# Spacing out the GpSimd indirect scatters and gathers with scratch memsets

A Trainium2 kernel in raw Bass, reviewed for correctness before it was run.

## The reference

~~~python
import numpy as np
import jax
import jax.numpy as jnp
def _softmax(x, axis=-1):
    return jax.nn.softmax(x, axis=axis)
def _gelu(x):
    return jax.nn.gelu(x, approximate=True)
def _silu(x):
    return jax.nn.silu(x)
def _sigmoid(x):
    return jax.nn.sigmoid(x)
def _layernorm(x, axis=-1, eps=1e-05):
    m = jnp.mean(x, axis=axis, keepdims=True)
    v = jnp.var(x, axis=axis, keepdims=True)
    return (x - m) / jnp.sqrt(v + eps)
def _scatter_add(tgt, idx, src, axis=0):
    return tgt.at[idx].add(src)
def _segment_sum(src, seg, n):
    return jax.ops.segment_sum(src, seg, n)
kernel_name = 'mk_vit_tower_d1_tok_img256_r4_34f72c'
def setup_inputs(seed: int=0):
    np.random.seed(seed)
    _w = jnp.asarray
    def _rec_inputs():
        import jax
        import jax.numpy as jnp
        _rk = jax.random.key(seed)
        x = -0.000392918 + 0.999932 * jax.random.normal(jax.random.fold_in(_rk, 1), (16, 1, 128, 512), jnp.float32)
        return x
    x = _rec_inputs()
    def _L0_tok_setup():
        import jax, jax.numpy as jnp
        import numpy as np
        PATCH = 8
        EMBED = 64
        N_MELS = 128
        N_FRAMES = 512
        BATCH = 64
        NUM_PATCHES = N_MELS // PATCH * (N_FRAMES // PATCH)
        key = jax.random.key(seed)
        k1, k2, k3, k4 = jax.random.split(key, 4)
        x = jax.random.normal(k1, (BATCH, 1, N_MELS, N_FRAMES), dtype=jnp.float32)
        W = jax.random.normal(k2, (EMBED, PATCH * PATCH), dtype=jnp.float32) * (1.0 / np.sqrt(PATCH * PATCH))
        b = jax.random.normal(k3, (EMBED,), dtype=jnp.float32) * 0.01
        pos_embed = jax.random.normal(k4, (1, NUM_PATCHES, EMBED), dtype=jnp.float32) * 0.02
        return {'x': x, 'W': W, 'b': b, 'pos_embed': pos_embed}
    _L0_tok_all = _L0_tok_setup()
    _L0_tok_in = {k: v for k, v in _L0_tok_all.items() if k in ('W', 'b', 'pos_embed')}
    del _L0_tok_all
    def _L0_attn_setup():
        import jax, jax.numpy as jnp
        import numpy as np
        IN_C = 64
        KEY_C = 64
        VAL_C = 64
        HEADS = 8
        key = jax.random.key(seed)
        ks = jax.random.split(key, 9)
        s = 0.02
        return {'x': jax.random.normal(ks[0], (4, 2048, IN_C), dtype=jnp.float32), 'Wk': jax.random.normal(ks[1], (KEY_C, IN_C), dtype=jnp.float32) * s, 'bk': jax.random.normal(ks[2], (KEY_C,), dtype=jnp.float32) * s, 'Wq': jax.random.normal(ks[3], (KEY_C, IN_C), dtype=jnp.float32) * s, 'bq': jax.random.normal(ks[4], (KEY_C,), dtype=jnp.float32) * s, 'Wv': jax.random.normal(ks[5], (VAL_C, IN_C), dtype=jnp.float32) * s, 'bv': jax.random.normal(ks[6], (VAL_C,), dtype=jnp.float32) * s, 'Wr': jax.random.normal(ks[7], (IN_C, VAL_C), dtype=jnp.float32) * s, 'br': jax.random.normal(ks[8], (IN_C,), dtype=jnp.float32) * s}
    _L0_attn_all = _L0_attn_setup()
    _L0_attn_in = {k: v for k, v in _L0_attn_all.items() if k in ('Wk', 'bk', 'Wq', 'bq', 'Wv', 'bv', 'Wr', 'br')}
    del _L0_attn_all
    def _L0_ffn_setup():
        import jax, jax.numpy as jnp
        import numpy as np
        D_MODEL = 64
        N_EXPERTS = 16
        HIDDEN = 128
        SCALE = 0.02
        key = jax.random.key(seed)
        ks = jax.random.split(key, 5)
        x = jax.random.normal(ks[0], (4, 2048, D_MODEL), dtype=jnp.float32)
        gate_w = jax.random.normal(ks[1], (D_MODEL, N_EXPERTS), dtype=jnp.float32) * SCALE
        gate_b = jnp.zeros((N_EXPERTS,), dtype=jnp.float32)
        w1 = jax.random.normal(ks[2], (N_EXPERTS, D_MODEL, HIDDEN), dtype=jnp.float32) * SCALE
        w2 = jax.random.normal(ks[3], (N_EXPERTS, D_MODEL, HIDDEN), dtype=jnp.float32) * SCALE
        w3 = jax.random.normal(ks[4], (N_EXPERTS, HIDDEN, D_MODEL), dtype=jnp.float32) * SCALE
        return {'x': x, 'gate_w': gate_w, 'gate_b': gate_b, 'w1': w1, 'w2': w2, 'w3': w3}
    _L0_ffn_all = _L0_ffn_setup()
    _L0_ffn_in = {k: v for k, v in _L0_ffn_all.items() if k in ('gate_w', 'gate_b', 'w1', 'w2', 'w3')}
    del _L0_ffn_all
    return {'x': x, 'L0_tok_W': _L0_tok_in['W'], 'L0_tok_b': _L0_tok_in['b'], 'L0_tok_pos_embed': _L0_tok_in['pos_embed'], 'L0_attn_Wk': _L0_attn_in['Wk'], 'L0_attn_bk': _L0_attn_in['bk'], 'L0_attn_Wq': _L0_attn_in['Wq'], 'L0_attn_bq': _L0_attn_in['bq'], 'L0_attn_Wv': _L0_attn_in['Wv'], 'L0_attn_bv': _L0_attn_in['bv'], 'L0_attn_Wr': _L0_attn_in['Wr'], 'L0_attn_br': _L0_attn_in['br'], 'L0_ffn_gate_w': _L0_ffn_in['gate_w'], 'L0_ffn_gate_b': _L0_ffn_in['gate_b'], 'L0_ffn_w1': _L0_ffn_in['w1'], 'L0_ffn_w2': _L0_ffn_in['w2'], 'L0_ffn_w3': _L0_ffn_in['w3']}
def reference(x, L0_tok_W, L0_tok_b, L0_tok_pos_embed, L0_attn_Wk, L0_attn_bk, L0_attn_Wq, L0_attn_bq, L0_attn_Wv, L0_attn_bv, L0_attn_Wr, L0_attn_br, L0_ffn_gate_w, L0_ffn_gate_b, L0_ffn_w1, L0_ffn_w2, L0_ffn_w3):
    import jax
    import jax.numpy as jnp
    def _L0_tok_ref(x, W, b, pos_embed):
        import jax, jax.numpy as jnp
        import numpy as np
        PATCH = 8
        EMBED = 64
        N_MELS = 128
        N_FRAMES = 512
        BATCH = 64
        NUM_PATCHES = N_MELS // PATCH * (N_FRAMES // PATCH)
        B = x.shape[0]
        mp, fp = (N_MELS // PATCH, N_FRAMES // PATCH)
        xs = x[:, 0]
        patches = xs.reshape(B, mp, PATCH, fp, PATCH).transpose(0, 1, 3, 2, 4).reshape(B, mp * fp, PATCH * PATCH)
        emb = jnp.einsum('bnk,ek->bne', patches, W) + b
        return emb + pos_embed
    def _L0_attn_ref(x, Wk, bk, Wq, bq, Wv, bv, Wr, br):
        import jax, jax.numpy as jnp
        import numpy as np
        IN_C = 64
        KEY_C = 64
        VAL_C = 64
        HEADS = 8
        n, N, c = x.shape
        xi = x.reshape(n, c, N)
        K = jnp.einsum('oc,ncs->nos', Wk, xi) + bk[None, :, None]
        Q = jnp.einsum('oc,ncs->nos', Wq, xi) + bq[None, :, None]
        V = jnp.einsum('oc,ncs->nos', Wv, xi) + bv[None, :, None]
        dk = KEY_C // HEADS
        dv = VAL_C // HEADS
        Kh = K.reshape(n, HEADS, dk, N)
        Qh = Q.reshape(n, HEADS, dk, N)
        Vh = V.reshape(n, HEADS, dv, N)
        Kh = jax.nn.softmax(Kh, axis=3)
        Qh = jax.nn.softmax(Qh, axis=2)
        ctx = jnp.einsum('nhks,nhvs->nhkv', Kh, Vh)
        att = jnp.einsum('nhkv,nhks->nhvs', ctx, Qh)
        agg = att.reshape(n, VAL_C, N)
        rep = jnp.einsum('ov,nvs->nos', Wr, agg) + br[None, :, None]
        out = rep + xi
        return jnp.transpose(out, (0, 2, 1))
    def _L0_ffn_ref(x, gate_w, gate_b, w1, w2, w3):
        import jax, jax.numpy as jnp
        import numpy as np
        D_MODEL = 64
        N_EXPERTS = 16
        HIDDEN = 128
        SCALE = 0.02
        n_experts = w1.shape[0]
        logits = jnp.einsum('bsd,de->bse', x, gate_w) + gate_b
        probs = jax.nn.softmax(logits, axis=-1)
        top_probs, top_idx = jax.lax.top_k(probs, 2)
        top_probs = top_probs / jnp.sum(top_probs, axis=-1, keepdims=True)
        dispatch = jnp.sum(jax.nn.one_hot(top_idx, n_experts, dtype=x.dtype) * top_probs[..., None], axis=-2)
        h1 = jnp.einsum('bsd,edh->bseh', x, w1)
        h2 = jnp.einsum('bsd,edh->bseh', x, w2)
        hidden = jax.nn.silu(h1) * h2
        expert_out = jnp.einsum('bseh,eho->bseo', hidden, w3)
        return jnp.einsum('bseo,bse->bso', expert_out, dispatch)
    h = _L0_tok_ref(x, L0_tok_W, L0_tok_b, L0_tok_pos_embed)
    h = h + _L0_attn_ref(_layernorm(h, axis=-1), L0_attn_Wk, L0_attn_bk, L0_attn_Wq, L0_attn_bq, L0_attn_Wv, L0_attn_bv, L0_attn_Wr, L0_attn_br)
    h = h + _L0_ffn_ref(_layernorm(h, axis=-1), L0_ffn_gate_w, L0_ffn_gate_b, L0_ffn_w1, L0_ffn_w2, L0_ffn_w3)
    return h
_drawn_inputs = setup_inputs
def setup_inputs(seed=0):
    import zlib
    import numpy as np
    out = dict(_drawn_inputs(seed))
    spreads = {'L0_ffn_gate_b': (0.0, 0.8)}
    factors = {'L0_tok_b': 6.007,
     'L0_tok_pos_embed': 2.849,
     'L0_attn_Wk': 8.0,
     'L0_attn_bk': 8.0,
     'L0_attn_Wq': 8.0,
     'L0_attn_bq': 8.0,
     'L0_attn_Wv': 8.0,
     'L0_attn_bv': 8.0,
     'L0_attn_Wr': 8.0,
     'L0_attn_br': 4.265,
     'L0_ffn_gate_w': 8.0,
     'L0_ffn_w1': 8.0,
     'L0_ffn_w2': 8.0,
     'L0_ffn_w3': 8.0}
    for name, (base, spread) in spreads.items():
        noise = np.random.default_rng([zlib.crc32(name.encode()), seed]).standard_normal(out[name].shape)
        drawn = base * np.exp(spread * noise) if base else spread * noise
        out[name] = jnp.asarray(drawn.astype(out[name].dtype))
    for name, factor in factors.items():
        out[name] = (out[name] * factor).astype(out[name].dtype)
    return out
~~~

## The kernel before

This version passed the check below.

Parts that the change does not touch are left out, as marked.

~~~python
from contextlib import ExitStack
import concourse.bass as bass
from concourse import mybir
F32 = mybir.dt.float32
F32R = mybir.dt.float32r
BF16 = mybir.dt.bfloat16
U32 = mybir.dt.uint32
ACT = mybir.ActivationFunctionType
ALU = mybir.AluOpType
AX_X = mybir.AxisListType.X
P = 128
IMAGES, MELS, FRAMES = 16, 128, 512
PATCH = 8
E = 64
TOKENS = (MELS // PATCH) * (FRAMES // PATCH)
HEAD = 8
HEADS2 = P // HEAD
EXPERTS, HIDDEN = 16, 128
EPS = 1e-5
PAIRS = IMAGES // 2
BLOCKS = TOKENS // P
COLS = 2 * BLOCKS
GROUP = 4
GROUPS = 12
TILES = GROUP * GROUPS
assert TILES * P >= 2 * 2 * TOKENS + (EXPERTS - 1) * (P - 1)
SLOTS = TILES * P
MIXW = E + 1
ATT = ((0, 3), (3, 6), (6, 8))
BIG = 3.0e38
ROOT = E ** -0.5
ROUNDS = 3
MAGIC = float(2 ** 23)
STEPS = 12
EMBED = (0, 1)
NORM1, MEAN = 2, 3
KEYS, KTURN, QUERIES, VALUES = 4, 5, 6, 7
CONTEXT, QTURN, ATTEND, NORM2 = 8, 9, 10, 11
LOGITS, RANK, BASE, OWNER = 12, 13, 14, 15
LAST_STEP = 15
LAG, SCATTER = 23, 15
def gather_from(m):
    return (45, 39, 38)[max(0, m - (PAIRS - 3))]
def sum_steps(m):
    return gather_from(m) + 4, gather_from(m) + 7
SPAN = STEPS * (PAIRS - 1) + sum_steps(PAIRS - 1)[1] + 1
GROUPS_ALL = GROUPS * PAIRS
def vit_kernel(nc, x, tok_w, tok_b, pos, wk, bk, wq, bq, wv, bv, wr, br, gate_w, gate_b, w1, w2, w3, out):
    xi_dram = nc.dram_tensor("xi_scratch", (2, 2, TOKENS, E), F32, kind="Internal").ap()
    rows_dram = [nc.dram_tensor(f"rows_scratch{n}", (SLOTS, 2 * E), F32, kind="Internal").ap() for n in range(3)]
    y_dram = [nc.dram_tensor(f"y_scratch{n}", (SLOTS, E), F32, kind="Internal").ap() for n in range(3)]
    with ExitStack() as ctx:
        def sb(name, shape, dt=F32):
            return ctx.enter_context(nc.sbuf_tensor(name, shape, dt))
        def bank(name, width=512):
            return ctx.enter_context(nc.psum_tensor(name, [P, width], F32))
        def sem(name):
            return ctx.enter_context(nc.semaphore(name))
        ident = sb("ident", [P, P])
        ones = sb("ones", [P, P])
        ones_r = sb("ones_r", [P, P], F32R)
        ones_b = sb("ones_b", [P, P], BF16)
        before_f = sb("before_f", [P, P])
        before_b = sb("before_b", [P, P], BF16)
        head_mask = sb("head_mask", [P, P])
        image_mask = sb("image_mask", [P, 2])
        block_mask = sb("block_mask", [P, BLOCKS])
        rev_id = sb("rev_id", [P, EXPERTS])
        tile_id = sb("tile_id", [EXPERTS, TILES])
        upto = sb("upto", [EXPERTS, EXPERTS])
        earlier = sb("earlier", [EXPERTS, COLS, EXPERTS])
        tok_in = sb("tok_in", [E, E])
        tok_mean = sb("tok_mean", [P, PATCH])
        w_patch = sb("w_patch", [P, PATCH, BLOCKS, E])
        w_mean = sb("w_mean", [P, PATCH, BLOCKS, 2])
        pos_in = sb("pos_in", [P, BLOCKS, E])
        emb_bias = sb("emb_bias", [P, E])
        pos_mean = sb("pos_mean", [P, BLOCKS])
        proj_k = sb("proj_k", [P, P])
        proj_qv = sb("proj_qv", [P, 2, P])
        wr_cols = sb("wr_cols", [P, 2, MIXW])
        wr_mean = sb("wr_mean", [P, 1])
        turn_cols = sb("turn_cols", [P, 2, MIXW])
        br_in = sb("br_in", [P, E])
        br_mean = sb("br_mean", [P, 1])
        br_cols = sb("br_cols", [P, 2, MIXW])
        k_bias = sb("k_bias", [P, 1])
        qv_bias = sb("qv_bias", [P, 2, 2, P], F32R)
        gate_in = sb("gate_in", [P, EXPERTS])
        gate_cols = sb("gate_cols", [P, 2, EXPERTS])
        gate_bias = sb("gate_bias", [P, EXPERTS])
        w_hi = sb("w_hi", [P, EXPERTS, 2, HIDDEN], F32R)
        w_lo = sb("w_lo", [P, EXPERTS, 2, HIDDEN], F32R)
        w3_sb = sb("w3_sb", [P, EXPERTS, E])
        x_in = sb("x_in", [P, 2, FRAMES])
        x_cols = sb("x_cols", [P, PATCH, P])
        squares = sb("squares", [P, 2 * BLOCKS * E])
        mean_emb = sb("mean_emb", [P, 2, BLOCKS])
        ssq1 = sb("ssq1", [P, 2, BLOCKS])
        rough = [sb(f"rough{n}", [P, COLS]) for n in range(2)]
        halved = [sb(f"halved{n}", [P, COLS]) for n in range(2)]
        squared = [sb(f"squared{n}", [P, COLS]) for n in range(2)]
        rstd1 = sb("rstd1", [P, 2, BLOCKS])
        xi = sb("xi", [P, 2, BLOCKS, E])
        base = sb("base", [P, BLOCKS, 2, E])
        hx = sb("hx", [P, TOKENS])
        kmax = sb("kmax", [P, 1])
        kmax_b = sb("kmax_b", [P, 1])
        kshift = sb("kshift", [P, 1])
        kexp = sb("kexp", [P, TOKENS])
        ksum = sb("ksum", [P, 1])
        kinv = sb("kinv", [P, 1])
        kT = sb("kT", [P, BLOCKS, P])
        vals = sb("vals", [P, BLOCKS, P])
        qmax = sb("qmax", [P, BLOCKS, HEADS2])
        qs = sb("qs", [P, BLOCKS, P])
        qsum = sb("qsum", [P, BLOCKS * HEADS2])
        qinv = sb("qinv", [P, BLOCKS * HEADS2])
        ctxT = sb("ctxT", [P, P])
        mix = sb("mix", [P, 2 * MIXW])
        qsT = kexp
        RING = 4
        tok_spread = kT[0:E, :, :]
        tok_w_all = vals[:, 0:4, :].rearrange("p t (a e) -> p (t a) e", e=E)
        proj_in = vals[0:E, 4:8, :].rearrange("p t (d e) -> p t d e", e=E)
        qv_bias_in = qs[0:1, 0:4, :].rearrange("p (j n) c -> p j n c", n=2)
        qv_hi = qs[0:1, 4:8, :].rearrange("p (j n) c -> p j n c", n=2).bitcast(F32R)
        h2 = [sb(f"h2_{n}", [P, BLOCKS, 2, E]) for n in range(RING)]
        mean_all = [sb(f"mean_all{n}", [P, BLOCKS, 2]) for n in range(RING)]
        ssq2 = sb("ssq2", [P, COLS])
        rstd2 = sb("rstd2", [P, COLS])
        z = sb("z", [P, BLOCKS, 2, E])
        z_parts = [sb(f"z_parts{n}", [P, BLOCKS, 2, 2, E], F32R) for n in range(2)]
        zT = squares
        logits = sb("logits", [P, COLS, EXPERTS])
        top = [sb(f"top{n}", [P, COLS]) for n in range(2)]
        at_top = sb("at_top", [P, COLS, EXPERTS])
        first = sb("first", [P, COLS])
        hot = [sb(f"hot{n}", [P, COLS, EXPERTS]) for n in range(2)]
        others = sb("others", [P, COLS, EXPERTS])
        hot_b = sb("hot_b", [P, COLS, EXPERTS], BF16)
        hot_sum = sb("hot_sum", [P, EXPERTS])
        margin = sb("margin", [P, COLS])
        odds = sb("odds", [P, COLS])
        odds_sum = sb("odds_sum", [P, COLS])
        gate = [[sb(f"gate{n}_{r}", [P, COLS]) for r in range(2)] for n in range(RING)]
        filled = sb("filled", [EXPERTS, 1])
        rounded = sb("rounded", [EXPERTS, 1])
        tiles = sb("tiles", [EXPERTS, 1])
        tiles_all = sb("tiles_all", [EXPERTS, P])
        ends = sb("ends", [EXPERTS, 1])
        past = sb("past", [EXPERTS, TILES])
        owner = [sb(f"owner{n}", [1, TILES], U32) for n in range(3)]
        placed = [sb(f"placed{r}", [P, COLS, EXPERTS]) for r in range(2)]
        place_f = sb("place_f", [P, 2, COLS])
        place = [sb(f"place{n}", [P, 2, COLS], U32) for n in range(RING)]
        rows = [sb(f"rows{n}", [P, GROUP, 2, E]) for n in range(3)]
        rowsT = [sb(f"rowsT{n}", [P, GROUP * P], F32R) for n in range(2)]
        tanh = sb("tanh", [P, GROUP, HIDDEN])
        twice = sb("twice", [P, GROUP, HIDDEN])
        hid = [sb(f"hid{n}", [P, GROUP, HIDDEN]) for n in range(2)]
        hidT = [sb(f"hidT{n}", [P, GROUP * P]) for n in range(2)]
        y = [sb(f"y{n}", [P, GROUP, E]) for n in range(2)]
        sums = sb("sums", [P, 4, TOKENS])
        w12_in = sums[:, :, :].rearrange("p a (e n h) -> p (a e) n h", n=2, h=HIDDEN)
        y_of = [sums[:, r, :].rearrange("p (t b e) -> p t b e", b=2, e=E) for r in range(2)]
        part = sums[:, 2, :].rearrange("p (t b e) -> p t b e", b=2, e=E)
        result = sums[:, 3, :].rearrange("p (t b e) -> p t b e", b=2, e=E)
        zeros = tanh
        turn_ps = bank("turn_ps")
        h_ps = bank("h_ps", 1024)
        hidT_ps = bank("hidT_ps")
        y_ps = bank("y_ps")
        wide_ps = bank("wide_ps", 1024)
        side_ps = bank("side_ps")
        names = """const_ready tok_in_done tok_spread_done tok_turned tok_centered w_patch_done pos_loaded pos_done
            small_in proj_turned weights_done experts_in experts_hi experts_ready rows_cleared rows_zeroed
            x_turned emb_ps_ready mean_ps_ready mean_emb_ready squared1 ssq1_ready root1_step rstd1_ready
            xi_ready base_ready xi_stored hx_in k_ps_ready kmax_ready kmax_b_ready kshift_ready k_exp
            kT_ps_ready kT_ready qv_ps_ready qmax_ready q_shifted v_ready q_exp qsum_ready qinv_ready
            q_ready ctx_ps_ready ctx_ready mix_ps_ready kinv_ready mix_scaled qT_ps_ready qsT_ready
            att_ps_ready h2_ready mean_ready squared2 ssq2_ready root2_step rstd2_ready z_ready z_hi_ready z_split
            zT_ps_ready zT_ready logits_ps_ready logits_ready picked hot_ready hot_sum_ready margin_ready odds_ready
            odds_sum_ready gate_ready gates_ready rank_ps_ready tiles_ready tiles_spread base_ps_ready ends_ready
            past_ready owner_ps_ready owner_ready ranked place_summed place_ready
            rowsT_ps_ready rowsT_ready h_done tanh_done twice_done hid_done hidT_ps_ready hidT_ready y_done y_ready
            part_ready gated_ready result_ready result_out""".split()
        S = {n: sem(n) for n in names}
        x_loaded = sem("x_loaded")
        scattered = [sem(f"scattered{n}") for n in range(3)]
        rows_in = [sem(f"rows_in{n}") for n in range(3)]
        y_stored = [sem(f"y_stored{n}") for n in range(2)]
        gathered = [sem(f"gathered{n}") for n in range(2)]
        block = ctx.enter_context(nc.Block())
        CONSTS = 15
        WEIGHTS = 7 + 6 + 2 + 2 + 10 + 2 + 1 + 2 + 3
        SMALL_DMAS = 8 + 2 + 1 + 8 + 2 + 1
        def steps_at(s):
            for m in range(PAIRS):
                k = s - STEPS * m
                if 0 <= k <= LAST_STEP:
                    yield m, k
        def sums_at(s):
            for m in range(PAIRS):
                for h in range(2):
                    if s == STEPS * m + sum_steps(m)[h]:
                        yield m, h
        def wait(eng, name, count):
            if count > 0:
                eng.wait_ge(S[name], count)
        def wait_on(eng, signal, count):
            if count > 0:
                eng.wait_ge(signal, count)
        def part_of(n):
            t0, t1 = ATT[n]
            src = (wide_ps[:, 0:512], wide_ps[:, 512:1024], side_ps[:, :])[n]
            return slice(t0, t1), src[:, 0:(t1 - t0) * 2 * MIXW].rearrange("p (t b e) -> p t b e", b=2, e=MIXW)
        @block.sync
        def _(sp):
            def small(dst, src, signal="small_in"):
                sp.dma_start(dst, src).then_inc(S[signal], 16)
            def load_x(m):
                wait(sp, "x_turned", m)
                for b in range(2):
                    for par in range(2):
                        src = x[2 * m + b, 0].rearrange("(t i2) f -> t i2 f", i2=2 * PATCH)[:, par * PATCH:(par + 1) * PATCH, :]
                        sp.dma_start(x_in[b * E:(b + 1) * E, par, :], src).then_inc(x_loaded, 16)
            def move_xi(m):
                wait(sp, "att_ps_ready", 3 * m)
                for b in range(2):
                    wait(sp, "xi_ready", 2 * m + b + 1)
                    sp.dma_start(xi_dram[m % 2, b].rearrange("(t s) e -> s t e", s=P), xi[:, b, :, :]).then_inc(S["xi_stored"], 16)
                wait(sp, "xi_stored", 32 * (m + 1))
                for b in range(2):
                    sp.dma_start(hx[b * E:(b + 1) * E, :],
                                 xi_dram[m % 2, b].rearrange("(c r) e -> c (r e)", r=TOKENS // E)).then_inc(S["hx_in"], 16)
            def load_rows(g):
                m, i = divmod(g, GROUPS)
                wait_on(sp, scattered[m % 3], 16 * 2 * COLS * (m // 3 + 1))
                wait(sp, "rowsT_ps_ready", g - 2)
                src = rows_dram[m % 3][i * GROUP * P:(i + 1) * GROUP * P, :].rearrange("(j s) (n e) -> s j n e", s=P, n=2)
                sp.dma_start(rows[g % 3][:, :, :, :], src).then_inc(rows_in[g % 3], 16)
            def store_y(g):
                m, i = divmod(g, GROUPS)
                if i == 0 and m >= 3:
                    for h in range(2):
                        wait_on(sp, gathered[h], 16 * COLS * (m - 2))
                wait(sp, "y_ready", g + 1)
                dst = y_dram[m % 3][i * GROUP * P:(i + 1) * GROUP * P, :].rearrange("(j s) e -> s j e", s=P)
                sp.dma_start(dst, y[g % 2][:, :, :]).then_inc(y_stored[g % 2], 16)
            def store_result(m, h):
                wait(sp, "result_ready", 2 * m + h + 1)
                for b in range(2):
                    t0 = h * BLOCKS // 2
                    dst = out[2 * m + b, t0 * P:(t0 + BLOCKS // 2) * P, :].rearrange("(t s) e -> s t e", s=P)
                    sp.dma_start(dst, result[:, t0:t0 + BLOCKS // 2, b, :]).then_inc(S["result_out"], 16)
            small(tok_in[:, :], tok_w, "tok_in_done")
            load_x(0)
            small(pos_in[:, :, :], pos[0].rearrange("(t s) e -> s t e", s=P), "pos_loaded")
            small(emb_bias[:, :], tok_b.partition_broadcast(P), "pos_loaded")
            for n, w in enumerate((wk, wq, wv, wr)):
                for d in range(2):
                    small(proj_in[:, n, d, :], w)
            for d in range(2):
                small(k_bias[d * E:(d + 1) * E, :], bk.unsqueeze(1))
            small(br_in[:, :], br.partition_broadcast(P))
            for n, bias in enumerate((bq, bv)):
                for j in range(2):
                    for d in range(2):
                        small(qv_bias_in[0:1, j, n, d * E:(d + 1) * E], bias.unsqueeze(0))
            for d in range(2):
                small(gate_in[d * E:(d + 1) * E, :], gate_w)
            small(gate_bias[:, :], gate_b.partition_broadcast(P))
            for n, w in enumerate((w1, w2)):
                for d in range(2):
                    small(w12_in[d * E:(d + 1) * E, :, n, :], w.rearrange("e d h -> d e h"), "experts_in")
            small(w3_sb[:, :, :], w3.rearrange("e h d -> h e d"), "experts_in")
            for s in range(SPAN):
                g = s - LAG
                if 0 <= g + 2 < GROUPS_ALL:
                    load_rows(g + 2)
                if 0 <= g - 2 < GROUPS_ALL:
                    store_y(g - 2)
                for m, k in steps_at(s):
                    if k == 1 and m + 1 < PAIRS:
                        load_x(m + 1)
                    if k == MEAN:
                        move_xi(m)
                    if k == MEAN and m == 0:
                        wait(sp, "rows_cleared", 1)
                        for n in range(3):
                            small(rows_dram[n].rearrange("(s r) e -> s (r e)", s=P).rearrange("s (i c) -> s i c", c=GROUP * HIDDEN),
                                  zeros[:, :, :].rearrange("p j h -> p (j h)").unsqueeze(1).broadcast_to([P, SLOTS * 2 * E // P // (GROUP * HIDDEN), GROUP * HIDDEN]),
                                  "rows_zeroed")
                for m, h in sums_at(s):
                    store_result(m, h)
            sp.wait_ge(S["result_out"], 16 * 4 * PAIRS)
            sp.wait_ge(S["rows_zeroed"], 16 * 3)
        @block.gpsimd
        def _(pool):
            gp = nc.gpsimd
            def ready(mm):
                mm.then_inc(S["const_ready"], 1)
            ready(gp.memset(ident[:, :], 0.0))
            ready(gp.memset(ones[:, :], 1.0))
            ready(gp.memset(head_mask[:, :], 1.0))
            ready(gp.memset(block_mask[:, :], 1.0))
            ready(gp.memset(image_mask[:, :], 1.0))
            gp.memset(zeros[:, :, :], 0.0).then_inc(S["rows_cleared"], 1)
            pool.wait_ge(S["const_ready"], 5)
            ready(gp.affine_select(out=ident[:, :], in_=ident[:, :], compare_op=ALU.not_equal, fill=1.0,
                                   base=0, pattern=[[-1, P]], channel_multiplier=1))
            hm = head_mask[:, :].rearrange("p (g j) -> p g j", j=HEAD)
            ready(gp.affine_select(out=hm, in_=hm, compare_op=ALU.is_ge, fill=0.0,
                                   base=0, pattern=[[-HEAD, HEADS2], [0, HEAD]], channel_multiplier=1))
            bm = block_mask[:, :]
            ready(gp.affine_select(out=image_mask[:, 0:1], in_=image_mask[:, 0:1], compare_op=ALU.is_ge, fill=0.0,
                                   base=E - 1, pattern=[[0, 1]], channel_multiplier=-1))
            ready(gp.affine_select(out=image_mask[:, 1:2], in_=image_mask[:, 1:2], compare_op=ALU.is_ge, fill=0.0,
                                   base=-E, pattern=[[0, 1]], channel_multiplier=1))
            pool.wait_ge(S["const_ready"], 9)
            ready(gp.affine_select(out=hm, in_=hm, compare_op=ALU.is_ge, fill=0.0,
                                   base=HEAD - 1, pattern=[[HEAD, HEADS2], [0, HEAD]], channel_multiplier=-1))
            pool.wait_ge(S["const_ready"], 10)
            ready(gp.tensor_tensor(bm, hm[:, 0:BLOCKS, 0], hm[:, BLOCKS:HEADS2, 0], ALU.add))
            ready(gp.iota(rev_id[:, :], [[-1, EXPERTS]], base=EXPERTS, channel_multiplier=0, allow_small_or_imprecise_dtypes=True))
            ready(gp.iota(tile_id[:, :], [[1, TILES]], base=0, channel_multiplier=0, allow_small_or_imprecise_dtypes=True))
            ready(gp.affine_select(out=before_f[:, :], in_=ones[:, :], compare_op=ALU.is_ge, fill=0.0,
                                   base=-1, pattern=[[1, P]], channel_multiplier=-1))
            ready(gp.affine_select(out=upto[:, :], in_=ones[0:EXPERTS, 0:EXPERTS], compare_op=ALU.is_ge, fill=0.0,
                                   base=0, pattern=[[1, EXPERTS]], channel_multiplier=-1))
            def split_experts():
                pool.wait_ge(S["experts_in"], 16 * 5)
                for i in range(4):
                    part_of_all = slice(i * EXPERTS // 4, (i + 1) * EXPERTS // 4)
                    gp.tensor_copy(w_hi[:, part_of_all, :, :], w12_in[:, part_of_all, :, :]).then_inc(S["experts_hi"], 1)
                    pool.wait_ge(S["experts_hi"], i + 1)
                    gp.tensor_tensor(w_lo[:, part_of_all, :, :], w12_in[:, part_of_all, :, :], w_hi[:, part_of_all, :, :].bitcast(F32),
                                     ALU.subtract).then_inc(S["experts_ready"], 1)
            def scatter(m, j):
                n = m % 3
                if j == 0:
                    wait(pool, "place_ready", m + 1)
                    wait(pool, "z_split", m + 1)
                    if m >= 3:
                        wait(pool, "rowsT_ps_ready", GROUPS * (m - 2))
                    else:
                        pool.wait_ge(S["rows_zeroed"], 16 * 3)
                for r in range(2):
                    gp.indirect_dma_start(rows_dram[n], bass.IndirectOffsetOnAxis(ap=place[m % RING][:, r, j:j + 1], axis=0),
                                          z_parts[m % 2][:, j // 2, j % 2, :, :].rearrange("p n e -> p (n e)").bitcast(F32),
                                          None).then_inc(scattered[n], 16)
            def gather(m, j):
                h = j // BLOCKS
                if j == 0:
                    for n in range(2):
                        wait_on(pool, y_stored[n], 16 * GROUPS // 2 * (m + 1))
                if j % BLOCKS == 0:
                    wait(pool, "part_ready", 2 * m + h - 1)
                    wait(pool, "gated_ready", 2 * m + h - 1)
                for r in range(2):
                    gp.indirect_dma_start(y_of[r][:, j // 2, j % 2, :], None, y_dram[m % 3],
                                          bass.IndirectOffsetOnAxis(ap=place[m % RING][:, r, j:j + 1], axis=0)).then_inc(gathered[h], 16)
            def columns_at(s, first):
                for m in range(PAIRS):
                    for j in range(COLS):
                        if STEPS * m + first(m) + j * STEPS // 2 // COLS == s:
                            yield m, j
            split_experts()
            for s in range(SPAN):
                if 0 <= s - LAG < GROUPS_ALL:
                    wait(pool, "rowsT_ps_ready", s - LAG + 1)
                for m, j in columns_at(s, lambda m: SCATTER):
                    scatter(m, j)
                for m, j in columns_at(s, gather_from):
                    gather(m, j)
        @block.scalar
        def _(act):
            sc = nc.scalar
            def turn_x(m):
                wait_on(act, x_loaded, 64 * (m + 1))
                wait(act, "mean_ps_ready", m)
                sc.activation(x_cols[:, :, :].rearrange("p j (r f) -> p r f j", r=2),
                              x_in[:, :, :].rearrange("p r (f j) -> p r f j", j=PATCH), ACT.Copy).then_inc(S["x_turned"], 1)
            def attend(m, k):
                if k == NORM1:
                    wait(act, "logits_ps_ready", m)
                    for b in range(2):
                        wait(act, "emb_ps_ready", 2 * m + b + 1)
                        sc.activation(squares[:, b * 512:(b + 1) * 512], wide_ps[:, b * 512:(b + 1) * 512],
                                      ACT.Square, scale=ROOT).then_inc(S["squared1"], 1)
                if k == MEAN:
                    wait(act, "h2_ready", 3 * m)
                    for b in range(2):
                        wait(act, "xi_ready", 2 * m + b + 1)
                        sc.activation(base[:, :, b, :], wide_ps[:, b * 512:(b + 1) * 512].rearrange("p (t e) -> p t e", e=E),
                                      ACT.Copy).then_inc(S["base_ready"], 1)
                if k == KTURN:
                    wait(act, "kshift_ready", m + 1)
                    wait(act, "att_ps_ready", 3 * m)
                    wait(act, "kinv_ready", m)
                    sc.activation(kexp[:, :], wide_ps[:, :], ACT.Exp, bias=kshift[:, 0:1], accum_out=ksum[:, 0:1]).then_inc(S["k_exp"], 1)
                if k == QUERIES:
                    wait(act, "kT_ps_ready", m + 1)
                    wait(act, "ctx_ps_ready", m)
                    sc.activation(kT[:, :, :].rearrange("p t c -> p (t c)"), wide_ps[:, :], ACT.Copy).then_inc(S["kT_ready"], 1)
                if k in (QUERIES, VALUES):
                    for r in ((0, 1), (2, 3))[k - QUERIES]:
                        wait(act, "q_shifted", 4 * m + r + 1)
                        wait(act, "ctx_ps_ready", m)
                        src = wide_ps[:, r % 2 * 512:(r % 2 + 1) * 512].rearrange("p (t n c) -> p t n c", t=2, n=2)
                        sc.activation(vals[:, 2 * r:2 * r + 2, :], src[:, :, 1, :], ACT.Copy).then_inc(S["v_ready"], 1)
                if k == VALUES:
                    wait(act, "q_shifted", 4 * m + 4)
                    sc.activation(qs[:, :, :], qs[:, :, :], ACT.Exp).then_inc(S["q_exp"], 1)
                if k == QTURN:
                    wait(act, "qT_ps_ready", m + 1)
                    sc.activation(qsT[:, :], wide_ps[:, :], ACT.Copy).then_inc(S["qsT_ready"], 1)
                if k == ATTEND:
                    wait(act, "h2_ready", 3 * m + 3)
                    wait(act, "ssq1_ready", m + 1)
                    sc.activation(squares[:, :], h2[m % RING][:, :, :, :].rearrange("p t b e -> p (t b e)"), ACT.Square,
                                  scale=ROOT).then_inc(S["squared2"], 1)
                if k == NORM2:
                    wait(act, "zT_ps_ready", m + 1)
                    sc.activation(zT[:, :], wide_ps[:, :], ACT.Copy).then_inc(S["zT_ready"], 1)
                if k == LOGITS:
                    wait(act, "z_ready", m + 1)
                    if m >= 2:
                        wait_on(act, scattered[(m - 2) % 3], 16 * 2 * COLS * ((m - 2) // 3 + 1))
                    sc.activation(z_parts[m % 2][:, :, :, 0, :], z[:, :, :, :], ACT.Copy).then_inc(S["z_hi_ready"], 1)
                if k == RANK:
                    wait(act, "margin_ready", m + 1)
                    wait(act, "gates_ready", m)
                    sc.activation(odds[:, :], margin[:, :], ACT.Exp).then_inc(S["odds_ready"], 1)
            def turn(g):
                wait(act, "rowsT_ps_ready", g + 1)
                wait(act, "h_done", g - 1)
                sc.activation(rowsT[g % 2][:, :], turn_ps[:, :], ACT.Copy).then_inc(S["rowsT_ready"], 1)
            def activate(g):
                wait(act, "h_done", g + 1)
                wait(act, "twice_done", g)
                if g == 0:
                    act.wait_ge(S["rows_zeroed"], 16 * 3)
                sc.activation(tanh[:, :, :], h_ps[:, :].rearrange("p (j n h) -> p j n h", j=GROUP, n=2)[:, :, 0, :],
                              ACT.Tanh, scale=0.5).then_inc(S["tanh_done"], 1)
            def copy_hidT(g):
                wait(act, "hidT_ps_ready", g + 1)
                wait(act, "y_done", g - 1)
                sc.activation(hidT[g % 2][:, :], hidT_ps[:, :], ACT.Copy).then_inc(S["hidT_ready"], 1)
            def copy_y(g):
                wait(act, "y_done", g + 1)
                wait_on(act, y_stored[g % 2], 16 * (g // 2))
                sc.activation(y[g % 2][:, :, :].rearrange("p j e -> p (j e)"), y_ps[:, 0:GROUP * E], ACT.Copy).then_inc(S["y_ready"], 1)
            def weigh(m, h):
                wait_on(act, gathered[h], 16 * COLS * (m + 1))
                wait(act, "gated_ready", 2 * m + h - 1)
                for j in range(h * BLOCKS, (h + 1) * BLOCKS):
                    mm = sc.activation(part[:, j // 2, j % 2, :], y_of[0][:, j // 2, j % 2, :], ACT.Identity,
                                       bias=mean_all[m % RING][:, j // 2, j % 2:j % 2 + 1], scale=gate[m % RING][0][:, j:j + 1])
                mm.then_inc(S["part_ready"], 1)
            turn_x(0)
            for s in range(SPAN):
                g = s - LAG
                if 0 <= g - 2 < GROUPS_ALL:
                    copy_y(g - 2)
                if 0 <= g < GROUPS_ALL:
                    activate(g)
                if 0 <= g - 1 < GROUPS_ALL:
                    copy_hidT(g - 1)
                if 0 <= g + 1 < GROUPS_ALL:
                    turn(g + 1)
                for m, k in steps_at(s):
                    attend(m, k)
                    if k == STEPS - 1 and m + 1 < PAIRS:
                        turn_x(m + 1)
                for m, h in sums_at(s):
                    weigh(m, h)
        @block.vector
        def _(dve):
            ve = nc.vector
            def setup_first():
                dve.wait_ge(S["tok_in_done"], 16)
                ve.tensor_copy(tok_spread[:, :, :].rearrange("e j (r i) -> e j r i", i=PATCH),
                               tok_in[:, :].rearrange("e (i j) -> e j i", j=PATCH).unsqueeze(2).broadcast_to([E, PATCH, P // PATCH, PATCH])
                               ).then_inc(S["tok_spread_done"], 1)
                dve.wait_ge(S["tok_turned"], 1)
                src = side_ps[:, :].rearrange("p (j e) -> p j e", e=E)
                ve.tensor_reduce(tok_mean[:, :], src, AX_X, ALU.add).then_inc(S["tok_centered"], 1)
                dve.wait_ge(S["tok_centered"], 1)
                ve.tensor_scalar(tok_mean[:, :], tok_mean[:, :], 1.0 / E, None, ALU.mult).then_inc(S["tok_centered"], 1)
                dve.wait_ge(S["tok_centered"], 2)
                ve.tensor_tensor(tok_w_all[:, :, :], src, tok_mean[:, :].unsqueeze(2).broadcast_to([P, PATCH, E]),
                                 ALU.subtract).then_inc(S["tok_centered"], 1)
                dve.wait_ge(S["tok_centered"], 3)
                dve.wait_ge(S["const_ready"], CONSTS)
                for t in range(BLOCKS):
                    ve.tensor_scalar(w_patch[:, :, t, :], tok_w_all[:, :, :], block_mask[:, t:t + 1], None,
                                     ALU.mult).then_inc(S["w_patch_done"], 1)
                for b in range(2):
                    ve.scalar_tensor_tensor(w_mean[:, :, :, b], tok_mean[:, :].unsqueeze(2).broadcast_to([P, PATCH, BLOCKS]),
                                            image_mask[:, b:b + 1], block_mask[:, :].unsqueeze(1).broadcast_to([P, PATCH, BLOCKS]),
                                            ALU.mult, ALU.mult).then_inc(S["w_patch_done"], 1)
                dve.wait_ge(S["pos_loaded"], 32)
                ve.tensor_tensor(pos_in[:, :, :], pos_in[:, :, :], emb_bias[:, :].unsqueeze(1).broadcast_to([P, BLOCKS, E]),
                                 ALU.add).then_inc(S["pos_done"], 1)
                dve.wait_ge(S["pos_done"], 1)
                ve.tensor_reduce(pos_mean[:, :], pos_in[:, :, :], AX_X, ALU.add).then_inc(S["pos_done"], 1)
                dve.wait_ge(S["pos_done"], 2)
                ve.tensor_scalar(pos_mean[:, :], pos_mean[:, :], 1.0 / E, None, ALU.mult).then_inc(S["pos_done"], 1)
                dve.wait_ge(S["pos_done"], 3)
                ve.tensor_tensor(pos_in[:, :, :], pos_in[:, :, :], pos_mean[:, :].unsqueeze(2).broadcast_to([P, BLOCKS, E]),
                                 ALU.subtract).then_inc(S["pos_done"], 1)
            def setup_rest():
                count = [0]
                def done(mm):
                    mm.then_inc(S["weights_done"], 1)
                    count[0] += 1
                def wait_done():
                    dve.wait_ge(S["weights_done"], count[0])
                done(ve.memset(proj_k[:, :], 0.0))
                done(ve.memset(proj_qv[:, :, :], 0.0))
                done(ve.tensor_scalar(qv_bias[:, :, :, :].rearrange("p j n c -> p (j n) c"),
                                      ones[:, :].unsqueeze(1).broadcast_to([P, 4, P]), 0.0, None, ALU.mult))
# ... lines 525 to 951 left out
_INS = ["x", "L0_tok_W", "L0_tok_b", "L0_tok_pos_embed", "L0_attn_Wk", "L0_attn_bk", "L0_attn_Wq", "L0_attn_bq",
        "L0_attn_Wv", "L0_attn_bv", "L0_attn_Wr", "L0_attn_br", "L0_ffn_gate_w", "L0_ffn_gate_b",
        "L0_ffn_w1", "L0_ffn_w2", "L0_ffn_w3"]
def kernel(**inputs):
# ... lines 956 to 960 left out
    for name in _INS:
        a = np.ascontiguousarray(inputs[name])
        arrays[f"in_{name}"] = a
        args.append(nc.dram_tensor(f"in_{name}", a.shape, mybir.dt.from_np(a.dtype), kind="ExternalInput").ap())
    out = nc.dram_tensor("out_0", (IMAGES, TOKENS, E), F32, kind="ExternalOutput").ap()
# ... lines 966 to 969 left out
~~~

## The change

The GpSimd queue issues each pair's 32 row scatters and 32 result gathers in bursts. The change puts a short GpSimd memset of a private 128 x 192 scratch tensor after every indirect DMA, so that the transfers are issued further apart and other traffic can fit between them. The dataflow, the semaphore counts and the schedule of steps stay as they were.

~~~diff
--- before.py
+++ after.py
@@ -153,8 +153,9 @@
         owner = [sb(f"owner{n}", [1, TILES], U32) for n in range(3)]
         placed = [sb(f"placed{r}", [P, COLS, EXPERTS]) for r in range(2)]
         place_f = sb("place_f", [P, 2, COLS])
         place = [sb(f"place{n}", [P, 2, COLS], U32) for n in range(RING)]
+        idle = sb("idle", [P, 192])
         rows = [sb(f"rows{n}", [P, GROUP, 2, E]) for n in range(3)]
         rowsT = [sb(f"rowsT{n}", [P, GROUP * P], F32R) for n in range(2)]
         tanh = sb("tanh", [P, GROUP, HIDDEN])
         twice = sb("twice", [P, GROUP, HIDDEN])
@@ -349,8 +350,9 @@
                 for r in range(2):
                     gp.indirect_dma_start(rows_dram[n], bass.IndirectOffsetOnAxis(ap=place[m % RING][:, r, j:j + 1], axis=0),
                                           z_parts[m % 2][:, j // 2, j % 2, :, :].rearrange("p n e -> p (n e)").bitcast(F32),
                                           None).then_inc(scattered[n], 16)
+                    pause()
             def gather(m, j):
                 h = j // BLOCKS
                 if j == 0:
                     for n in range(2):
@@ -360,13 +362,16 @@
                     wait(pool, "gated_ready", 2 * m + h - 1)
                 for r in range(2):
                     gp.indirect_dma_start(y_of[r][:, j // 2, j % 2, :], None, y_dram[m % 3],
                                           bass.IndirectOffsetOnAxis(ap=place[m % RING][:, r, j:j + 1], axis=0)).then_inc(gathered[h], 16)
+                    pause()
             def columns_at(s, first):
                 for m in range(PAIRS):
                     for j in range(COLS):
                         if STEPS * m + first(m) + j * STEPS // 2 // COLS == s:
                             yield m, j
+            def pause():
+                gp.memset(idle[:, :], 0.0)
             split_experts()
             for s in range(SPAN):
                 if 0 <= s - LAG < GROUPS_ALL:
                     wait(pool, "rowsT_ps_ready", s - LAG + 1)
~~~

## The check

The check is the build for the chip, then a run in the instruction-level simulator with its race detector on. The run must end, and the outputs must be finite and agree with the reference within bounds. The ways it can end:

A. it passes
B. a data race: two accesses to the same memory (SBUF, PSUM or DRAM) that nothing orders, a PSUM bank conflict among them
C. a semaphore race: a wait that different increments can meet, or an increment or clear that is not ordered with a wait and can change what the wait sees
D. deadlock or hang: instructions wait on each other for ever, whether the build finds the cycle, the simulator stops, or the run times out
E. NaN or inf turns up in an output or on the way
F. wrong values: finite, but they differ from the reference by more than the check allows
G. a read of memory that was never written or still holds another tile's data, or an access out of bounds
H. the build refuses the kernel: no space, an operand or instruction that the hardware rules do not allow, or a check of the builder such as low-precision accumulation
I. the chip stops the program with an error

## The review, before the run

The change adds one SBUF tensor, `idle`, and one instruction, `gp.memset(idle[:, :], 0.0)`, after each indirect DMA in `scatter` and `gather`. No semaphore, wait, index or shape of the old code is altered.

**Least trusted place: `idle` written repeatedly with no semaphore.** There are 16 columns x 2 ranks x 2 phases x 8 pairs = 512 memsets, all over the same bytes. None carries `then_inc`, and no wait is placed between two of them on purpose. Inside a burst, two memsets are separated only by an indirect DMA on the same queue.

This is a pure write after write on one engine. In the cases checked here a rewritten buffer has a reader, and that reader's semaphore also orders the two writes. `tanh` waits for `twice_done`, `rowsT` for `h_done`, and `part` for `gated_ready`. `idle` has no reader, so it has no such edge.

Closing arguments:
- Both writes come from one in-order queue. The Trainium skill's "GPSIMD Engine Reference" says core k serves the same 16 partitions in every instruction and starts the next instruction after finishing its share of the last. The same core therefore writes the same bytes in program order.
- The documented GpSimd hazard is a read of partitions that another core wrote. The measured VectorE hazard is a read after write. This is neither, because `idle` is never read and every write stores 0.0.
- The passing kernel already relies on in-order completion within an engine. `weigh` issues eight activations and puts `then_inc(S["part_ready"], 1)` only on the last.

What stays open is whether the race detector demands a semaphore for any same-engine overlap, a harmless write pair included. That is the main route to failure.

**SBUF space.** The `sb` allocations add up to about 199.4 KB per partition before rounding. The largest are `w_patch`, `w_hi`, `w_lo`, `h2`, `z_parts` and `sums`, at 16,384 bytes each. `idle` adds 192 x 4 = 768 bytes, giving about 200.2 KB. The usable amount is about 208 KiB, or 212,992 bytes, so it fits with some 12 KB left. 768 is a multiple of 32, so the later tensors keep their alignment.

**Aliasing.** `idle` is its own `sb` allocation. It does not overlap `place`, `z_parts`, `y_of` or `zeros`, which in-flight DMAs read or write. No other engine names it.

**Python scoping.** `pause` is defined after `scatter` and `gather`, but in the same enclosing function and before `split_experts()` and the loop that calls them. The closure resolves at call time.

**Semaphore counts.** `scattered[n]` still gets 16 x 32 per pair, matching `16 * 2 * COLS * (m // 3 + 1)` in `load_rows`. `gathered[h]` still gets 16 x 16 per pair, matching `16 * COLS * (m + 1)` in `weigh`. Each `.then_inc` still sits on the indirect DMA, and the memset adds no increment.

**Reuse in flight.** `place[m % RING]`, `z_parts[m % 2]` and `y_of` are released by semaphores, not by timing, so slower issue does not weaken them. `z_parts` is rewritten on ScalarE only after `scattered[(m - 2) % 3]` reaches its full count. The gather destinations keep their `part_ready` and `gated_ready` waits.

**Deadlock.** The memset waits on nothing, so it adds no edge to the wait graph. Pool's waits stay in the same order. At roughly 165 ns of streaming each plus dispatch, 512 memsets delay Pool but cannot stop it. VectorE may hold the shared port pair against a memset, but only for the length of one instruction.

**Operand rules and numerics.** An fp32 memset into SBUF is a form GpSimd already uses here (`ident`, `zeros`). No PSUM operand is involved. No computed value depends on `idle`, and no uninitialised read is introduced.

Chances: A 0.57, B 0.35, C 0.01, D 0.02, E 0.005, F 0.015, G 0.01, H 0.015, I 0.005.

Forecast: A

## The result

The version failed with a data race.

~~~text
RaceCondition: Single-core race (core 0)
WRITE(idle) without proper synchronization with prior op WRITE(idle) which is Pool instruction #31, but this WRITE is only synchronized with Pool instructions through #28.
Prior Instruction I-767 :  PL Memset out=[dt.float32@idle_set:[[192, 128], [1, 192]]] mode=Const constant=0 
Current Instruction I-771 :  PL Memset out=[dt.float32@idle_set:[[192, 128], [1, 192]]] mode=Const constant=0 
~~~

## The repair

A later version passed the same check. Against the failing version:

~~~diff
--- before.py
+++ after.py
@@ -179,19 +179,19 @@
             x_turned emb_ps_ready mean_ps_ready mean_emb_ready squared1 ssq1_ready root1_step rstd1_ready
             xi_ready base_ready xi_stored hx_in k_ps_ready kmax_ready kmax_b_ready kshift_ready k_exp
             kT_ps_ready kT_ready qv_ps_ready qmax_ready q_shifted v_ready q_exp qsum_ready qinv_ready
             q_ready ctx_ps_ready ctx_ready mix_ps_ready kinv_ready mix_scaled qT_ps_ready qsT_ready
             att_ps_ready h2_ready mean_ready squared2 ssq2_ready root2_step rstd2_ready z_ready z_hi_ready z_split
             zT_ps_ready zT_ready logits_ps_ready logits_ready picked hot_ready hot_sum_ready margin_ready odds_ready
             odds_sum_ready gate_ready gates_ready rank_ps_ready tiles_ready tiles_spread base_ps_ready ends_ready
             past_ready owner_ps_ready owner_ready ranked place_summed place_ready
             rowsT_ps_ready rowsT_ready h_done tanh_done twice_done hid_done hidT_ps_ready hidT_ready y_done y_ready
-            part_ready gated_ready result_ready result_out""".split()
+            part_ready gated_ready result_ready result_out idled""".split()
         S = {n: sem(n) for n in names}
         x_loaded = sem("x_loaded")
         scattered = [sem(f"scattered{n}") for n in range(3)]
         rows_in = [sem(f"rows_in{n}") for n in range(3)]
         y_stored = [sem(f"y_stored{n}") for n in range(2)]
         gathered = [sem(f"gathered{n}") for n in range(2)]
         block = ctx.enter_context(nc.Block())
         CONSTS = 15
         WEIGHTS = 7 + 6 + 2 + 2 + 10 + 2 + 1 + 2 + 3
@@ -364,19 +364,22 @@
                     gp.indirect_dma_start(y_of[r][:, j // 2, j % 2, :], None, y_dram[m % 3],
                                           bass.IndirectOffsetOnAxis(ap=place[m % RING][:, r, j:j + 1], axis=0)).then_inc(gathered[h], 16)
                     pause()
             def columns_at(s, first):
                 for m in range(PAIRS):
                     for j in range(COLS):
                         if STEPS * m + first(m) + j * STEPS // 2 // COLS == s:
                             yield m, j
             def pause():
-                gp.memset(idle[:, :], 0.0)
+                wait(pool, "idled", pauses[0])
+                gp.memset(idle[:, :], 0.0).then_inc(S["idled"], 1)
+                pauses[0] += 1
+            pauses = [0]
             split_experts()
             for s in range(SPAN):
                 if 0 <= s - LAG < GROUPS_ALL:
                     wait(pool, "rowsT_ps_ready", s - LAG + 1)
                 for m, j in columns_at(s, lambda m: SCATTER):
                     scatter(m, j)
                 for m, j in columns_at(s, gather_from):
                     gather(m, j)
         @block.scalar
~~~

## Which parts matter

Each of these was run through the same check:

- only the part of the repair at lines 188 to 188 (from `part_ready gated_ready result_ready result_out""".split()`) of the failing version: failed with a data race, as before

## Why

**The fault.** `pause()` contains one instruction, `gp.memset(idle[:, :], 0.0)`. It writes the whole of `idle` on every call, carries no `.then_inc`, and has no wait in front of it. Every call after the first overwrites bytes that an earlier Pool instruction wrote, and no semaphore says that the earlier write has finished.

**How the message arises.** The first burst shows it most simply. `columns_at` places column j at step `STEPS * m + first(m) + j * STEPS // 2 // COLS`. For pair 0 with `SCATTER` = 15, the offset j * 12 // 2 // 16 is 0 for j = 0, 1 and 2.

Step 15 therefore runs three columns with two DMAs each, and so six calls of `pause()`. The waits in `scatter` stand under `if j == 0:`, ahead of the first DMA. At s = 15, `s - LAG` is -8, so the `rowsT_ps_ready` wait is not issued either. The Pool stream is then DMA, memset, DMA, memset, with no wait from the first of these memsets to the sixth.

The tool describes this situation. The current write of `idle` "is only synchronized with Pool instructions through #28", while the earlier write is Pool instruction #31. On the detector's account, the order that Pool has observed reaches #28 and no further. Program order on the same engine did not count as order between the two writes.

The `.then_inc(scattered[n], 16)` on the DMA between two memsets does not help. It signals that the DMA has landed, not that the memset has finished, and Pool does not wait on `scattered` in the code shown.

**The repair.** `pause()` now does `wait(pool, "idled", pauses[0])`, attaches `.then_inc(S["idled"], 1)` to the memset, and adds one to the Python counter. Call number c, counting from zero, waits for c increments, which means every earlier memset has completed. The first call passes 0, and `wait` skips a count of 0. Pool is the only engine shown that touches `idled`, so each count has one meaning.

The increment and the wait supply the order. The counter provides the right number. The word `idled` in the names list only creates the semaphore. The run with that line alone failed with a data race as before, so the cure lies in the lines inside `pause()` and the line `pauses = [0]`. No run separates those from one another.

**Cure or silence.** The order is real: each memset now starts after the one before has finished. It protects no data, though. Every write stores 0.0 and nothing reads `idle`, so no output depended on the missing order. The repair gives the checker the edge it requires. Removing the pauses would also remove the race, since that is the version before, which passed.

**Not settled.** The message does not say which calls of `pause()` its two instructions are, and the numbers #28 and #31 are not counted out here. Only the first failure is printed, so nothing shows how many later pairs the detector would also have reported. Whether the pauses improved the timing is not shown.

## On a chip

Only the checker objects, as far as the evidence goes: every write stores 0.0 into bytes that nothing reads. This rests on the code, and on the Trainium skill's "GPSIMD Engine Reference", by which each core serves its own sixteen partitions and finishes its share of one instruction before it starts the next. No chip run is shown.

## The review in hindsight

The review named the exact place, `idle` rewritten with no semaphore, gave B 0.35, and still chose A. It left the question about the checker open, but leaned to A on arguments about the chip: "This is neither, because `idle` is never read and every write stores 0.0." That shows the race is harmless. It does not show that the detector accepts it.

The precedent it offered also does not fit: "The passing kernel already relies on in-order completion within an engine." In `weigh`, the eight activations write different columns. Their one increment on the last is an event that `gather` waits on before it fills `y_of` again. The memsets of `idle` carry no increment, and the only increments Pool issues after them are those of the DMAs, so no wait in this kernel vouches for them.

The code hinted the other way, though each of the instructions below also reads the bytes it waits for. On the same queue, `pool.wait_ge(S["const_ready"], 5)` stands before the masks are rewritten in place, `pool.wait_ge(S["const_ready"], 9)` before `hm` is rewritten again, and `pool.wait_ge(S["experts_hi"], i + 1)` before `w_hi` is read back. The review itself noted that the rewritten buffers it checked had a semaphore edge and that `idle` had none.

Its checks of space, scoping, counts and deadlock raised nothing that the run contradicted.

## What to carry to other kernels

When a change adds a dummy instruction as a delay, treat its scratch buffer like any other buffer: a second Pool write to the same bytes needs a wait or an explicit drain after the first, even on the same engine and even if nobody reads the result. Program order on Pool did not satisfy the race detector in this run. A wait on a count raised by the previous write did in the run of the later version. Keep the question of whether an overlap harms data apart from the question of whether the check accepts it.
